# Far column gather: six-step staging ring that borrows the row one-hot buffer, with new near/far and part boundaries

A Trainium2 kernel in raw Bass, reviewed for correctness before it was run.

## The reference

~~~python
import numpy as np
import jax
import jax.numpy as jnp
def _softmax(x, axis=-1):
    return jax.nn.softmax(x, axis=axis)
def _gelu(x):
    return jax.nn.gelu(x, approximate=True)
def _silu(x):
    return jax.nn.silu(x)
def _sigmoid(x):
    return jax.nn.sigmoid(x)
def _layernorm(x, axis=-1, eps=1e-05):
    m = jnp.mean(x, axis=axis, keepdims=True)
    v = jnp.var(x, axis=axis, keepdims=True)
    return (x - m) / jnp.sqrt(v + eps)
def _scatter_add(tgt, idx, src, axis=0):
    return tgt.at[idx].add(src)
def _segment_sum(src, seg, n):
    return jax.ops.segment_sum(src, seg, n)
kernel_name = 'mk_gnn_preln_d1_gnn_r8_a7d820'
def setup_inputs(seed: int=0):
    np.random.seed(seed)
    _w = jnp.asarray
    def _rec_inputs():
        import jax
        import jax.numpy as jnp
        _gk = jax.random.key(seed)
        x = 1.875e-06 + 0.1 * jax.random.normal(jax.random.fold_in(_gk, 1), (18750, 64), jnp.float32)
        _s = jax.random.randint(jax.random.fold_in(_gk, 2), (150000,), 0, 18750, jnp.int32)
        _d = jax.random.randint(jax.random.fold_in(_gk, 3), (150000,), 0, 18750, jnp.int32)
        _loop = jnp.arange(18750, dtype=jnp.int32)
        src = jnp.concatenate([_s, _d, _loop])
        dst = jnp.concatenate([_d, _s, _loop])
        _o = jnp.argsort(dst, stable=True)
        src = src[_o]
        dst = dst[_o]
        edge_weight1 = jax.random.uniform(jax.random.fold_in(_gk, 12), (318750, 1), jnp.float32, 0.0, 0.999998)
        return (x, src, dst, edge_weight1)
    x, src, dst, edge_weight1 = _rec_inputs()
    def _L0_gnn_setup():
        import jax, jax.numpy as jnp
        import numpy as np
        GAMMA = -0.45
        ZETA = 1.05
        EPS_NOISE = 1e-07
        EPS_DEG = 1e-06
        N_NODES = 18750
        N_EDGES = 125000
        DIM = 64
        def _denoise_gcn_layer(x, row, col, noise, nbW, nbb, selfW, selfb, attW, attb):
            f1 = x[row]
            f2 = x[col]
            h1 = jax.nn.relu(f1 @ nbW + nbb)
            h2 = jax.nn.relu(f2 @ selfW + selfb)
            log_alpha = jnp.concatenate([h1, h2], axis=1) @ attW + attb
            u = jnp.clip(noise, EPS_NOISE, 1.0 - EPS_NOISE)
            gate = jax.nn.sigmoid(jnp.log(u) - jnp.log1p(-u) + log_alpha)
            mask = jnp.clip(gate * (ZETA - GAMMA) + GAMMA, 0.0, 1.0)[:, 0]
            rowsum = jax.ops.segment_sum(mask, row, num_segments=N_NODES) + EPS_DEG
            d_inv_sqrt = jnp.clip(rowsum ** (-0.5), 0.0, 10.0)
            vals = mask * d_inv_sqrt[row] * d_inv_sqrt[col]
            msg = vals[:, None] * f2
            return jax.ops.segment_sum(msg, row, num_segments=N_NODES)
        key = jax.random.key(seed)
        ks = jax.random.split(key, 16)
        features = jax.random.normal(ks[0], (N_NODES, DIM), dtype=jnp.float32) * 0.1
        row = jax.random.randint(ks[1], (N_EDGES,), 0, N_NODES, dtype=jnp.int32)
        col = jax.random.randint(ks[2], (N_EDGES,), 0, N_NODES, dtype=jnp.int32)
        noise0 = jax.random.uniform(ks[3], (N_EDGES, 1), dtype=jnp.float32)
        noise1 = jax.random.uniform(ks[4], (N_EDGES, 1), dtype=jnp.float32)
        s = 1.0 / np.sqrt(DIM)
        def lin(k, fan_in, fan_out):
            return jax.random.uniform(k, (fan_in, fan_out), jnp.float32, -s, s)
        params = {'nbW0': lin(ks[5], DIM, DIM), 'nbb0': jnp.zeros((DIM,), jnp.float32), 'selfW0': lin(ks[6], DIM, DIM), 'selfb0': jnp.zeros((DIM,), jnp.float32), 'attW0': lin(ks[7], 2 * DIM, 1), 'attb0': jnp.zeros((1,), jnp.float32), 'nbW1': lin(ks[8], DIM, DIM), 'nbb1': jnp.zeros((DIM,), jnp.float32), 'selfW1': lin(ks[9], DIM, DIM), 'selfb1': jnp.zeros((DIM,), jnp.float32), 'attW1': lin(ks[10], 2 * DIM, 1), 'attb1': jnp.zeros((1,), jnp.float32)}
        return dict(features=features, row=row, col=col, noise0=noise0, noise1=noise1, **params)
    _L0_gnn_all = _L0_gnn_setup()
    _L0_gnn_in = {k: v for k, v in _L0_gnn_all.items() if k in ('nbW0', 'nbb0', 'selfW0', 'selfb0', 'attW0', 'attb0', 'nbW1', 'nbb1', 'selfW1', 'selfb1', 'attW1', 'attb1')}
    del _L0_gnn_all
    return {'x': x, 'src': src, 'dst': dst, 'edge_weight1': edge_weight1, 'L0_gnn_nbW0': _L0_gnn_in['nbW0'], 'L0_gnn_nbb0': _L0_gnn_in['nbb0'], 'L0_gnn_selfW0': _L0_gnn_in['selfW0'], 'L0_gnn_selfb0': _L0_gnn_in['selfb0'], 'L0_gnn_attW0': _L0_gnn_in['attW0'], 'L0_gnn_attb0': _L0_gnn_in['attb0'], 'L0_gnn_nbW1': _L0_gnn_in['nbW1'], 'L0_gnn_nbb1': _L0_gnn_in['nbb1'], 'L0_gnn_selfW1': _L0_gnn_in['selfW1'], 'L0_gnn_selfb1': _L0_gnn_in['selfb1'], 'L0_gnn_attW1': _L0_gnn_in['attW1'], 'L0_gnn_attb1': _L0_gnn_in['attb1']}
def reference(x, src, dst, edge_weight1, L0_gnn_nbW0, L0_gnn_nbb0, L0_gnn_selfW0, L0_gnn_selfb0, L0_gnn_attW0, L0_gnn_attb0, L0_gnn_nbW1, L0_gnn_nbb1, L0_gnn_selfW1, L0_gnn_selfb1, L0_gnn_attW1, L0_gnn_attb1):
    import jax
    import jax.numpy as jnp
    def _L0_gnn_ref(features, row, col, noise0, noise1, nbW0, nbb0, selfW0, selfb0, attW0, attb0, nbW1, nbb1, selfW1, selfb1, attW1, attb1):
        import jax, jax.numpy as jnp
        import numpy as np
        GAMMA = -0.45
        ZETA = 1.05
        EPS_NOISE = 1e-07
        EPS_DEG = 1e-06
        N_NODES = 18750
        N_EDGES = 125000
        DIM = 64
        def _denoise_gcn_layer(x, row, col, noise, nbW, nbb, selfW, selfb, attW, attb):
            f1 = x[row]
            f2 = x[col]
            h1 = jax.nn.relu(f1 @ nbW + nbb)
            h2 = jax.nn.relu(f2 @ selfW + selfb)
            log_alpha = jnp.concatenate([h1, h2], axis=1) @ attW + attb
            u = jnp.clip(noise, EPS_NOISE, 1.0 - EPS_NOISE)
            gate = jax.nn.sigmoid(jnp.log(u) - jnp.log1p(-u) + log_alpha)
            mask = jnp.clip(gate * (ZETA - GAMMA) + GAMMA, 0.0, 1.0)[:, 0]
            rowsum = jax.ops.segment_sum(mask, row, num_segments=N_NODES) + EPS_DEG
            d_inv_sqrt = jnp.clip(rowsum ** (-0.5), 0.0, 10.0)
            vals = mask * d_inv_sqrt[row] * d_inv_sqrt[col]
            msg = vals[:, None] * f2
            return jax.ops.segment_sum(msg, row, num_segments=N_NODES)
        x0 = features
        x1 = _denoise_gcn_layer(x0, row, col, noise0, nbW0, nbb0, selfW0, selfb0, attW0, attb0)
        x2 = _denoise_gcn_layer(x1, row, col, noise1, nbW1, nbb1, selfW1, selfb1, attW1, attb1)
        return x0 + x1 + x2
    h = jnp.maximum(_layernorm(x, axis=-1), 0.0)
    x = x + _L0_gnn_ref(h, src, dst, edge_weight1, edge_weight1, L0_gnn_nbW0, L0_gnn_nbb0, L0_gnn_selfW0, L0_gnn_selfb0, L0_gnn_attW0, L0_gnn_attb0, L0_gnn_nbW1, L0_gnn_nbb1, L0_gnn_selfW1, L0_gnn_selfb1, L0_gnn_attW1, L0_gnn_attb1)
    return x
_drawn_inputs = setup_inputs
def setup_inputs(seed=0):
    import zlib
    import numpy as np
    out = dict(_drawn_inputs(seed))
    spreads = {'L0_gnn_nbb0': (0.0, 0.8),
     'L0_gnn_selfb0': (0.0, 0.8),
     'L0_gnn_nbb1': (0.0, 0.8),
     'L0_gnn_selfb1': (0.0, 0.8)}
    factors = {'L0_gnn_nbW0': 3.231,
     'L0_gnn_selfW0': 2.739,
     'L0_gnn_nbW1': 8.0,
     'L0_gnn_selfW1': 8.0,
     'L0_gnn_attW1': 8.0}
    for name, (base, spread) in spreads.items():
        noise = np.random.default_rng([zlib.crc32(name.encode()), seed]).standard_normal(out[name].shape)
        drawn = base * np.exp(spread * noise) if base else spread * noise
        out[name] = jnp.asarray(drawn.astype(out[name].dtype))
    for name, factor in factors.items():
        out[name] = (out[name] * factor).astype(out[name].dtype)
    return out
~~~

## The kernel before

This version passed the check below.

Parts that the change does not touch are left out, as marked.

~~~python
import concourse.bass as bass
from concourse import mybir
from contextlib import ExitStack
N, D, E = 18750, 64, 318750
P = 128
HI = -(-N // P)
NP = P * HI
CH = 8
SE = CH * P
RJ = 3
RP = -(-E // (SE * RJ))
NS = RP * RJ
NB = 144
NA = NS - NB
NLAST = 48
NC = NS * CH
RW = RJ * SE
PARTS = ((0, NA), (NA, NS - NLAST), (NS - NLAST, NS))
EP = NS * SE
PAD_ROW = NP
TABLE_ROWS = NP + P
GAMMA, ZETA = -0.45, 1.05
EPS_NOISE, EPS_DEG, EPS_LN = 1e-7, 1e-6, 1e-5
PIECES = 7
PH = HI // PIECES
PW = PH * D
YP = 3
YW = HI // YP * D
ZW = TABLE_ROWS * D // P // 8
GH = 3
NG = HI // GH
GP = PH // GH
assert HI % PIECES == 0 and PH % GH == 0 and GP % 2 == 1 and NA % 4 == 0 and NB % 4 == 0
def build(nc, x, src, dst, noise, params, out):
    f32, bf16, i32, u16 = mybir.dt.float32, mybir.dt.bfloat16, mybir.dt.int32, mybir.dt.uint16
    ALU, ACT, AX = mybir.AluOpType, mybir.ActivationFunctionType, mybir.AxisListType
    row_d = nc.dram_tensor("row_d", (EP,), u16).ap()
    rlo_d = nc.dram_tensor("rlo_d", (EP,), u16).ap()
    crel_d = nc.dram_tensor("crel_d", (EP,), u16).ap()
    a_d = [nc.dram_tensor(f"a_d{L}", (NP + 1, 1), f32).ap() for L in range(2)]
    base_d = nc.dram_tensor("base_d", (NS,), i32).ap()
    b_d = [nc.dram_tensor(f"b_d{L}", (NP, 3), bf16).ap() for L in range(2)]
    clo_d = nc.dram_tensor("clo_d", (EP,), u16).ap()
    acc_d = nc.dram_tensor("acc_d", (P, HI * D), f32).ap()
    y_d = [nc.dram_tensor(f"y_d{L}", (NP, D), f32).ap() for L in range(2)]
    tab_d = [[nc.dram_tensor(f"tab_d{L}_{k}", (TABLE_ROWS, D), f32).ap() for k in range(CH)] for L in range(2)]
    ctx = ExitStack()
    with ctx:
        def sb(name, shape, dt):
            return ctx.enter_context(nc.sbuf_tensor(name, shape, dt))
        def sem(name):
            return ctx.enter_context(nc.semaphore(name))
# ... lines 53 to 65 left out
        Z = sb("Z", [P, CH * (P + HI)], f32)
        G = sb("G", [P, 2, CH, D], f32)
# ... lines 68 to 75 left out
        W = [sb(f"W{L}", [D, 2 * D], f32) for L in range(2)]
# ... lines 77 to 85 left out
        arow = sb("arow", [P, 2, CH], f32)
        npid = sb("npid", [P, 1], f32)
        st = sb("st", [P, 2, PH], f32)
        eps = sb("eps", [P, 2], f32)
        dinv = sb("dinv", [P, HI], f32)
        ridx = sb("ridx", [P, 4, CH], i32)
        cidx = sb("cidx", [P, 2, CH], i32)
        cnt = sb("cnt", [P, CH], f32)
        dtmp = sb("dtmp", [P, CH], f32)
        psG = ctx.enter_context(nc.psum_tensor("psG", [P, 6, 512], f32))
        psR = ctx.enter_context(nc.psum_tensor("psR", [P, 2, 512], f32))
        bt = sb("bt", [P, HI, 3], bf16)
        bw = sb("bw", [P, 4, 4], bf16)
        yw = sb("yw", [P, 2, D], f32)
        bases = sb("bases", [1, NS], i32)
        span = sb("span", [P, 3, RJ], f32)
        wide = sb("wide", [P, 2], f32)
        local = sb("local", [P, 1], i32)
        OCb = Z[:, 0:SE].bitcast(bf16).rearrange("p (h n) -> p h n", h=2)
        dist = Z[:, SE:SE + SE // 2].bitcast(bf16)
        OC = Z[:, 0:2 * SE].rearrange("p (h n) -> p h n", h=2)
        junk = [t.rearrange("p (k n) -> p k n", k=CH) for t in
                (Sw[:, :, :, :].rearrange("p a k n -> p (a k n)")[:, 0:CH * HI], Z[:, 0:CH * HI])]
        junk2 = work[:, 4 * CH * D:4 * CH * D + SE].rearrange("p (k n) -> p k n", k=CH)
        Xs = Z[:, 1536:1536 + 2 * GH * D].rearrange("p (s n) -> p s n", s=2)
        hT = [Z[0:D, s * GH * P:(s + 1) * GH * P] for s in range(2)]
        rT = [Z[:, (2 + s) * GH * P:(3 + s) * GH * P] for s in range(2)]
        X = [work, cur]
        Y = [cur, work]
        A = [work[0:RP, i * RW:(i + 1) * RW] for i in range(3)]
        B = [cur[0:RP, i * RW:(i + 1) * RW] for i in range(3)]
        U = [t[0:RP, 0:RW // 2].bitcast(u16) for t in (logit, ga, gb, rowf)]
        OB = [t[:, 0:2 * CH * HI].rearrange("p (h k n) -> p h k n", h=2, k=CH) for t in Y]
        OAw = [t[:, 2400:2400 + 2 * SE].rearrange("p (h k n) -> p h k n", h=2, k=CH) for t in Y]
        OA = [t[:, 4480:4480 + SE].bitcast(bf16).rearrange("p (h n k) -> p h n k", h=2, k=CH) for t in Y]
# ... lines 121 to 129 left out
        s_lo = [sem("s_lo_r"), sem("s_lo_c")]
        s_oh = [sem("s_oh_r"), sem("s_oh_c")]
        s_g = [sem("s_g_r"), sem("s_g_c")]
        s_sel = [sem("s_sel_r"), sem("s_sel_c")]
        s_ob = sem("s_ob")
        s_oab, s_acm, s_R = sem("s_oab"), sem("s_acm"), sem("s_R")
        s_y, s_yd = sem("s_y"), sem("s_yd")
        s_oaw, s_own = sem("s_oaw"), sem("s_own")
        s_dist, s_z, s_sg, s_ai, s_gc = (sem(n) for n in ("s_dist", "s_z", "s_sg", "s_ai", "s_gc"))
        s_ar = [sem("s_ar0"), sem("s_ar1")]
        s_at, s_atd = sem("s_at"), sem("s_atd")
        s_span, s_wide, s_local, s_basd, s_bases, s_bt, s_btd = (sem(n) for n in ("s_span", "s_wide", "s_local", "s_basd", "s_bases", "s_bt", "s_btd"))
        s_rl, s_cb, s_bw, s_cb2, s_yw = ([sem(f"{n}{h}") for h in range(2)] for n in ("s_rl", "s_cb", "s_bw", "s_cb2", "s_yw"))
        s_fb = [sem(f"s_fb{v}") for v in range(2)]
        s_fw = [sem(f"s_fw{u}") for u in range(4)]
        s_oc, s_ge, s_gev = sem("s_oc"), sem("s_ge"), sem("s_gev")
        s_zero = [sem("s_zero0"), sem("s_zero1")]
        s_rb = [sem("s_rb0"), sem("s_rb1")]
        s_cnt, s_idx, s_sw, s_pm, s_mo = (sem(n) for n in ("s_cnt", "s_idx", "s_sw", "s_pm", "s_mo"))
        s_gat = [sem("s_gat0"), sem("s_gat1")]
        s_tab = [sem(f"s_tab{k}") for k in range(CH)]
        s_tl = [sem(f"s_tl{k}") for k in range(4)]
        s_accl, s_fin = sem("s_accl"), sem("s_fin")
        s_add, s_piece, s_outd = sem("s_add"), sem("s_piece"), sem("s_outd")
        def slot(u):
            return u % GP % 2
        def lag(u):
            return 1 if u % GP == 0 else 2
        def wait(eng, semaphore, value):
            if not isinstance(value, int) or value > 0:
                eng.wait_ge(semaphore, value)
        def steps(eng, first, end, body):
            body(first)
            with eng.Fori(first + 1, end - 1) as i:
                body(i)
            body(end - 1)
        def far_bc(u):
            return (row_bc, lo_bc)[u // 2][:, u % 2, :]
        def rows_dma(eng, dram, tile, width, total, semaphore):
            full = total // width
            cut = full // 16 * 16
            for a, b in ((0, cut), (cut, full)):
                eng.dma_start(tile[a:b, 0:width], dram[a * width:b * width].rearrange("(p f) -> p f", f=width)).then_inc(semaphore, 16)
            rest = total - full * width
            eng.dma_start(tile[full:full + 1, 0:rest], dram[full * width:total].rearrange("(p f) -> p f", p=1)).then_inc(semaphore, 16)
        xv = x.rearrange("n d -> (n d)")
        block = ctx.enter_context(nc.Block())
        @block.sync
        def _(sp):
            sp.wait_ge(s_pad, 1)
# ... lines 180 to 219 left out
            for L in range(2):
                base = L * NS
                sp.wait_ge(s_bt, L + 1)
                sp.dma_start(b_d[L].rearrange("(p f) o -> p (f o)", p=P), bt[:, :, :].rearrange("p f o -> p (f o)")).then_inc(s_btd, 16)
                sp.wait_ge(s_btd, 16 * (L + 1))
                sp.wait_ge(s_at, L + 1)
                sp.dma_start(a_d[L][0:NP, :].rearrange("(p f) o -> p (f o)", p=P), at[:, :]).then_inc(s_atd, 16)
                sp.dma_start(a_d[L][NP:NP + 1, :], zero[0:1, 0:1]).then_inc(s_atd, 16)
                def load_lo(i):
                    for t, d in enumerate((rlo_d, clo_d)):
                        wait(sp, s_oh[t], base + i)
                        sp.dma_start(lo_bc[:, t, :], d[bass.ds(i * SE, SE)].rearrange("(o f) -> o f", o=1).to_broadcast([P, SE])).then_inc(s_lo[t], 16)
                def load_cols_local(i):
                    later = not isinstance(i, int) or i > NA // 4
                    for v, pair in enumerate((row_bc, lo_bc)):
                        t = i * 4 + 2 * v
                        if later:
                            sp.wait_ge(s_oh[1], base + t - 2)
                        sp.dma_start(pair[:, :, :].rearrange("p h e -> p (h e)"),
                                     crel_d[bass.ds(t * SE, 2 * SE)].rearrange("(o f) -> o f", o=1).to_broadcast([P, 2 * SE])).then_inc(s_fb[v], 16)
                        if later:
                            sp.wait_ge(s_g[1], base + t - 3)
                        sp.dma_start(bw[:, 2 * v, 0:3], b_d[L][bass.ds(window(t), P), :]).then_inc(s_fw[2 * v], 16)
                def load_lo_local(i):
                    for h in range(2):
                        t = i * 2 + h
                        wait(sp, s_oh[0], L * NA + t - 1)
                        sp.dma_start(lo_bc[:, h, :], spread(rlo_d, t)).then_inc(s_rl[h], 16)
                        wait(sp, s_oh[1], base + t - 1)
                        sp.dma_start(row_bc[:, h, :], spread(crel_d, t)).then_inc(s_cb[h], 16)
                        wait(sp, s_g[1], base + t - 1)
                        sp.dma_start(bw[:, h, 0:3], b_d[L][bass.ds(window(t), P), :]).then_inc(s_bw[h], 16)
                with sp.If(is_local):
                    steps(sp, 0, NA // 2, load_lo_local)
                    sp.wait_ge(s_oh[0], NA * (L + 1))
                    sp.wait_ge(s_oh[1], base + NA)
                    sp.wait_ge(s_g[1], base + NA)
                    steps(sp, NA // 4, NS // 4, load_cols_local)
                with sp.Else():
                    steps(sp, 0, NS, load_lo)
                def store_y():
                    for p_ in range(YP):
                        a, b = p_ * YW, (p_ + 1) * YW
                        sp.wait_ge(s_y, L * YP + p_ + 1)
                        sp.dma_start(y_d[L].rearrange("(p f) d -> p (f d)", p=P)[:, a:b], Y[L][:, a:b]).then_inc(s_yd, 16)
                    sp.wait_ge(s_yd, 16 * YP * (L + 1))
                def load_row(i):
                    for h in range(2):
                        wait(sp, s_sw, base + i * 2 + h - 1)
                        sp.dma_start(row_bc[:, h, :], row_d[bass.ds((i * 2 + h) * SE, SE)].rearrange("(o f) -> o f", o=1).to_broadcast([P, SE])).then_inc(s_rb[h], 16)
                def load_row_local(i):
                    for h in range(2):
                        t = i * 2 + h
                        wait(sp, s_sw, base + t - 1)
                        sp.dma_start(row_bc[:, h, :], spread(row_d, t)).then_inc(s_rb[h], 16)
                        wait(sp, s_oc, base + t - 1)
                        sp.dma_start(lo_bc[:, h, :], spread(crel_d, t)).then_inc(s_cb2[h], 16)
                        if isinstance(i, int) and i == 0 and h == 0:
                            store_y()
                        wait(sp, s_ge, base + t - 1)
                        sp.dma_start(yw[:, h, :], y_d[L][bass.ds(window(t), P), :]).then_inc(s_yw[h], 16)
                with sp.If(is_local):
                    sp.wait_ge(s_oh[1], base + NS)
                    if L == 0:
                        load_row_local(0)
# ... lines 285 to 302 left out
                def load_piece(i):
                    for k in range(CH):
                        wait(sp, s_add, (L * PIECES + i) * CH + k - 3)
                        t = tab_d[L][k][0:NP, :].rearrange("(p f) d -> p (f d)", p=P)
                        sp.dma_start(work[:, (k % 4) * PW:(k % 4 + 1) * PW], t[:, bass.ds(i * PW, PW)]).then_inc(s_tl[k % 4], 16)
# ... lines 308 to 312 left out
        def _(pool):
            pool.iota(iota[:, :], [[1, HI]], base=0, channel_multiplier=0, allow_small_or_imprecise_dtypes=True).then_inc(s_const, 1)
            pool.iota(pid[:, :], [[0, 1]], base=0, channel_multiplier=1, allow_small_or_imprecise_dtypes=True).then_inc(s_const, 1)
            pool.iota(npid[:, :], [[0, 1]], base=0, channel_multiplier=-1, allow_small_or_imprecise_dtypes=True).then_inc(s_const, 1)
            pool.iota(trash[:, :], [[0, 1]], base=NP, channel_multiplier=1, allow_small_or_imprecise_dtypes=True).then_inc(s_const, 1)
            pool.memset(ident[:, :], 0.0).then_inc(s_const, 1)
            pool.memset(earlier[:, :], 1.0).then_inc(s_const, 1)
# ... lines 320 to 331 left out
            for L in range(2):
# ... lines 333 to 337 left out
                def keep(i, h):
                    pool.wait_ge(s_ar[h], (mine // 2 + i + 1) * 16 * CH)
                    pool.tensor_copy(ga[:, bass.ds((i * 2 + h + NA) * CH, CH)], arow[:, h, :]).then_inc(s_gc, 1)
                def fetch(i, last=False):
                    for h in range(2):
                        pool.wait_ge(s_ai, mine + i * 2 + h + 1)
# ... lines 344 to 364 left out
                def add_messages(t, u):
                    pool.wait_ge(s_mo, base + t + 1)
                    for k in range(CH):
                        wait(pool, s_tab[k], (base + t) * 16)
                        pool.nop(nofuse=True)
                        pool.indirect_dma_start(
                            out=tab_d[L][k], out_offset=bass.IndirectOffsetOnAxis(ap=ridx[:, u, k:k + 1], axis=0),
                            in_=Mo[:, u, k, :], in_offset=None, compute_op=ALU.add).then_inc(s_tab[k], 16)
                def body_local(i):
                    for u in range(4):
# ... lines 375 to 395 left out
        def _(act):
# ... lines 397 to 408 left out
            for L in range(2):
                base = L * NS
                def stage(p_, u):
                    n = L * NG + p_ * GP + u
                    wait(act, s_T, n + 1 - lag(u))
                    act.activation(Xs[:, slot(u), :], X[L][:, bass.ds((p_ * GP + u) * (GH * D), GH * D)], ACT.Copy).then_inc(s_stg, 1)
                def transposed(p_, u):
                    n = L * NG + p_ * GP + u
                    act.wait_ge(s_T, n + 1)
                    wait(act, s_mm, n + 1 - lag(u))
                    act.activation(hT[slot(u)], psG[0:D, slot(u), 0:GH * P], ACT.Copy).then_inc(s_hT, 1)
                def hidden(p_, u):
                    n = L * NG + p_ * GP + u
                    act.wait_ge(s_mm, n + 1)
                    wait(act, s_sm, n + 1 - lag(u))
                    act.activation(rT[slot(u)], psG[:, 2 + slot(u), 0:GH * P], ACT.Relu, bias=bias[L][:, 0:1]).then_inc(s_rT, 1)
                def keep_ab(p_, u):
                    g = p_ * GP + u
                    act.wait_ge(s_sm, L * NG + g + 1)
                    act.activation(ab[:, bass.ds(g * GH, GH), :].rearrange("p h t -> p (h t)"),
                                   psG[:, 4 + slot(u), 0:2 * GH], ACT.Copy).then_inc(s_ab, 1)
                def node_piece(p_):
                    last = isinstance(p_, int) and p_ == PIECES - 1
                    for u in range(GP):
                        if not last and u == GP - 2:
                            if L == 0:
                                deviations(p_ + 1)
                            act.wait_ge(s_xp, L * PIECES + p_ + 2)
                        if not (last and u >= GP - 2):
                            stage(p_, u + 2)
# ... lines 439 to 441 left out
                        if not isinstance(p_, int) or p_ * GP + u > 0:
                            keep_ab(p_, u - 1)
                act.wait_ge(s_xp, L * PIECES + 1)
                stage(0, 0)
                stage(0, 1)
# ... lines 447 to 449 left out
                def col_one_hot(i):
                    for h in range(2):
                        t = i * 2 + h
                        act.wait_ge(s_cb[h], (L * NA // 2 + i + 1) * 16)
                        wait(act, s_oh[1], base + t)
                        act.activation(dist, row_bc[:, h, :], ACT.Abs, bias=npid[:, 0:1]).then_inc(s_dist, 1)
                        act.wait_ge(s_dist, L * NA + t + 1)
                        wait(act, s_g[1], base + t - 1)
                        act.activation(OCb[:, h, :], dist, ACT.Relu, bias=1.0, scale=-1.0).then_inc(s_oh[1], 1)
                with act.If(is_local):
                    steps(act, 0, NA // 2, col_one_hot)
                with act.Else():
                    act.nop()
                def weigh(i):
                    for h in range(2):
                        t = i * 2 + h
                        act.wait_ge(s_oab, base + t + 1)
                        wait(act, s_acm, base + t - 1)
                        for k in range(CH - 1):
                            act.activation(OAw[L][:, h, k, :], OA[L][:, h, :, k], ACT.Copy,
                                           scale=ga[:, bass.ds(t * CH + k, 1)]).then_inc(s_oaw, 1)
                def load_windows(i):
                    for u in (1, 3):
                        t = i * 4 + u
                        if not isinstance(i, int) or i > NA // 4:
                            act.wait_ge(s_g[1], base + t - 3)
                        first = act.value_load(bases[0:1, bass.ds(t, 1)], min_val=0, max_val=NP - P)
                        act.dma_start(bw[:, u, 0:3], b_d[L][bass.ds(first, P), :]).then_inc(s_fw[u], 16)
                for part, (a, b) in enumerate(PARTS):
                    if part == 1:
                        with act.If(is_local):
                            act.wait_ge(s_g[1], base + NA)
                            steps(act, NA // 4, NS // 4, load_windows)
                        with act.Else():
                            act.nop()
                    act.wait_ge(s_z, len(PARTS) * L + part + 1)
                    act.activation(gb[:, a * CH:b * CH], ga[:, a * CH:b * CH], ACT.Sigmoid).then_inc(s_sg, 1)
                    act.wait_ge(s_mask, len(PARTS) * L + part + 1)
                    steps(act, a // 2, b // 2, weigh)
                act.wait_ge(s_v2a, 2 + PIECES + L)
                act.activation(dinv[:, :], abr[:, 0, :], ACT.Sqrt).then_inc(s_a2v, 1)
                def messages(t, u):
                    act.wait_ge(s_pm, base + t + 1)
                    for k in range(CH):
                        wait(act, s_tab[k], (base + t - 3) * 16)
                    act.activation(Mo[:, u, :, :].rearrange("p k d -> p (k d)"), psG[:, u % 2, :], ACT.Copy).then_inc(s_mo, 1)
                def body(i):
                    for u in range(4):
                        messages(i * 4 + u, u)
                def body_local(i):
                    for u in range(4):
                        t, h = i * 4 + u, u % 2
                        act.wait_ge(s_ge, base + t + 1)
                        wait(act, s_pm, base + t - 1)
                        act.activation(G[:, h, :, :].rearrange("p k d -> p (k d)"), psG[:, 2 + h, :], ACT.Copy).then_inc(s_gev, 1)
                        messages(t, u)
                with act.If(is_local):
# ... lines 507 to 519 left out
            act.dma_start(flat[full * HI * D:N * D].rearrange("(p f) -> p f", p=1), cur[full:full + 1, 0:tail]).then_inc(s_outd, 16)
            act.wait_ge(s_outd, 16 * (2 * PIECES + 1))
        @block.vector
        def _(dve):
# ... lines 524 to 563 left out
            for a, d in enumerate(dest):
                dv = d[:, :].rearrange("q (p j k) -> q j k p", j=RJ, k=CH)
                for j in range(RJ):
                    for kk in range(2):
# ... lines 568 to 570 left out
                        dve.tensor_copy(dv[:, j, 4 * kk:4 * kk + 4, :],
                                        psG[:, n % 6, 0:4 * RP].rearrange("q (k p) -> q k p", k=4)).then_inc(s_tpe, 1)
                        n += 1
            dve.wait_ge(s_tpe, n)
# ... lines 575 to 579 left out
            dve.wait_ge(s_wide, 1)
            dve.tensor_scalar(local[:, :], wide[:, 1:2], float(P - 1), None, ALU.is_le).then_inc(s_local, 1)
            dve.wait_ge(s_local, 1)
            is_local = dve.value_load(local[0:1, 0:1], min_val=0, max_val=1)
# ... lines 584 to 588 left out
            for p_ in range(PIECES):
# ... lines 590 to 600 left out
                link(dve.tensor_tensor(piece(work), piece(work), s0.unsqueeze(2).to_broadcast([P, PH, D]), ALU.mult))
                dve.tensor_scalar(piece(work), piece(work), 0.0, None, ALU.max).then_inc(s_xp, 1)
                dve.wait_ge(s_xp, p_ + 1)
                link(dve.tensor_tensor(piece(cur), piece(cur), piece(work), ALU.add))
            dve.sem_inc(s_acc, 1)
            for L in range(2):
# ... lines 607 to 617 left out
                def one_hot(t, i):
                    dve.wait_ge(s_lo[t], (base + i + 1) * 16)
                    wait(dve, s_g[t], base + i)
                    dve.tensor_scalar(ones_lo[:, t, :], lo_bc[:, t, :], pid[:, 0:1], None, ALU.is_equal).then_inc(s_oh[t], 1)
                def select(t, i):
                    dve.wait_ge(s_g[t], base + i + 1)
                    wait(dve, s_sel[t], base + i)
                    for k in range(CH):
# ... lines 626 to 630 left out
                    ins.then_inc(s_sel[t], 1)
                def gather(i, last=False):
                    one_hot(1, i)
                    select(0, i)
# ... lines 635 to 637 left out
                def row_one_hot(i, h):
                    dve.wait_ge(s_rl[h], (L * NA // 2 + i + 1) * 16)
                    wait(dve, s_g[0], L * NA + i * 2 + h - 1)
                    dve.tensor_scalar(ones_lo[:, h, :], lo_bc[:, h, :], pid[:, 0:1], None, ALU.is_equal).then_inc(s_oh[0], 1)
                def gather_local(i, last=False):
                    for h in range(2):
                        t = i * 2 + h
                        if not (last and h == 1):
                            row_one_hot(i + h, 1 - h)
                        dve.wait_ge(s_g[0], L * NA + t + 1)
                        wait(dve, s_sel[0], L * NA + t)
                        for k in range(CH):
                            c = t * CH + k
                            ins = dve.scalar_tensor_tensor(
                                junk[0][:, k, :], iota[:, :], hif[:, bass.ds(c, 1)],
                                psG[:, 3 * h + k // 3, (k % 3) * HI:(k % 3 + 1) * HI], ALU.is_equal, ALU.mult,
                                accum_out=ga[:, bass.ds(c, 1)])
                        ins.then_inc(s_sel[0], 1)
                        col_values(t, psR[:, 0, 0:3 * CH])
                def col_values(t, parts):
                    dve.wait_ge(s_g[1], base + t + 1)
                    dve.tensor_reduce(gb[:, bass.ds(t * CH, CH)], parts.rearrange("p (k m) -> p k m", m=3), AX.X, ALU.add).then_inc(s_sel[1], 1)
                def gather_cols(i, last=False):
                    for u in range(4):
                        if not (last and u == 3):
                            far_one_hot(i + (u + 1) // 4, (u + 1) % 4)
                        col_values(i * 4 + u, psG[:, u % 2, 0:3 * CH])
                def far_one_hot(i, u):
                    dve.wait_ge(s_fb[u // 2], (i - NA // 4 + L * NB // 4 + 1) * 16)
                    wait(dve, s_g[1], base + i * 4 + u - 1)
                    dve.tensor_scalar(OCb[:, u % 2, :], far_bc(u), pid[:, 0:1], None, ALU.is_equal).then_inc(s_oh[1], 1)
                with dve.If(is_local):
                    row_one_hot(0, 0)
                    gather_local(0)
                    with dve.Fori(1, NA // 2 - 1) as i:
                        gather_local(i)
                    gather_local(NA // 2 - 1, True)
                    dve.wait_ge(s_sel[0], NA * (L + 1))
                    dve.wait_ge(s_sel[1], base + NA)
                with dve.Else():
                    one_hot(0, 0)
                    with dve.Fori(0, NS - 1) as i:
                        gather(i)
                    gather(NS - 1, True)
                    dve.wait_ge(s_sel[0], base + NS)
                    dve.wait_ge(s_sel[1], base + NS)
# ... lines 684 to 691 left out
                def scatter(i):
                    for h in range(2):
                        t = i * 2 + h
                        wait(dve, s_acm, base + t - 1)
                        dve.tensor_tensor(OA[L][:, h, :, :], iota8[:, :, :],
                                          lof[:, bass.ds(t * CH, CH)].unsqueeze(1).to_broadcast([P, P, CH]), ALU.is_equal).then_inc(s_oab, 1)
                        dve.tensor_tensor(OB[L][:, h, :, :], iota[:, :].unsqueeze(1).to_broadcast([P, CH, HI]),
                                          hif[:, bass.ds(t * CH, CH)].unsqueeze(2).to_broadcast([P, CH, HI]), ALU.is_equal).then_inc(s_ob, 1)
                        dve.wait_ge(s_oab, base + t + 1)
                        dve.tensor_scalar(OAw[L][:, h, CH - 1, :], OA[L][:, h, :, CH - 1], ga[:, bass.ds(t * CH + CH - 1, 1)],
                                          None, ALU.mult).then_inc(s_own, 1)
                if L == 0:
                    dve.wait_ge(s_accd, 16)
                mask(0, *PARTS[0])
                steps(dve, 0, NA // 2, scatter)
                with dve.If(is_local):
                    far_one_hot(NA // 4, 0)
                    gather_cols(NA // 4)
                    with dve.Fori(NA // 4 + 1, NS // 4 - 1) as i:
                        gather_cols(i)
                    gather_cols(NS // 4 - 1, True)
                    dve.wait_ge(s_sel[1], base + NS)
                with dve.Else():
                    dve.nop()
                for part in (1, 2):
                    a, b = PARTS[part]
                    with dve.If(is_local):
                        dve.wait_ge(s_gc, NB * L + b - NA)
                    with dve.Else():
                        dve.nop()
                    mask(part, a, b)
                    steps(dve, a // 2, b // 2, scatter)
                dve.wait_ge(s_R, L + 1)
                dve.tensor_scalar(abr[:, 0, :], psR[:, 1, 0:HI], EPS_DEG, None, ALU.add).then_inc(s_v2a, 1)
                dve.wait_ge(s_a2v, 3 + PIECES + L)
                link(dve.reciprocal(abr[:, 1, :], dinv[:, :]))
                link(dve.tensor_scalar(dinv[:, :], abr[:, 1, :], 0.0, 10.0, ALU.max, ALU.min))
# ... lines 729 to 736 left out
                def body(i, by_window):
                    for u in range(4):
# ... lines 739 to 754 left out
                        if by_window:
                            dve.wait_ge(s_cb2[h], (base // 2 + i * 2 + u // 2 + 1) * 16)
                            wait(dve, s_ge, base + t - 1)
                            dve.tensor_scalar(OC[:, h, :], lo_bc[:, h, :], pid[:, 0:1], None, ALU.is_equal).then_inc(s_oc, 1)
                        wait(dve, s_pm, base + t - 1)
                        for k in range(CH):
# ... lines 761 to 767 left out
                def combine(i):
                    S = work[:, 4 * PW:5 * PW]
                    C = cur[:, bass.ds(i * PW, PW)]
# ... lines 771 to 773 left out
                    for k in range(CH):
                        n = (L * PIECES + i) * CH + k
                        dve.wait_ge(s_tl[k % 4], 16 * ((L * PIECES + i) * 2 + k // 4 + 1))
                        T = work[:, (k % 4) * PW:(k % 4 + 1) * PW]
                        if k == 0:
                            if L == 0:
                                dve.wait_ge(s_xp, PIECES + i)
                            dve.tensor_copy(S, T).then_inc(s_add, 1)
                        else:
# ... lines 783 to 796 left out
        def _(pe):
# ... lines 798 to 813 left out
            for L in range(2):
# ... lines 815 to 830 left out
                def node_piece(p_):
                    for u in range(GP):
# ... lines 833 to 836 left out
                        wait(pe, s_rT, n + 1 - lag(u))
                        pe.matmul(psG[:, 2 + slot(u), 0:GH * P], W[L][:, :], hT[slot(u)], start=True, stop=True).then_inc(s_mm, 1)
                        if not isinstance(p_, int) or p_ * GP + u > 0:
                            scores(p_, u - 1)
# ... lines 841 to 845 left out
                def gather(i):
                    for t in range(2):
                        pe.wait_ge(s_oh[t], base + i + 1)
                        wait(pe, s_sel[t], base + i)
                        for k in range(CH):
                            for m in range(3):
                                ins = pe.matmul(psG[:, 3 * t + k // 3, (k % 3) * HI:(k % 3 + 1) * HI],
                                                ones_lo[:, t, k * P:(k + 1) * P], abs3[:, m, t, :], start=m == 0, stop=m == 2)
                        ins.then_inc(s_g[t], 1)
                def col_parts(t, h, b_window, out_of, waited):
                    pe.wait_ge(s_oh[1], base + t + 1)
                    wait(pe, s_sel[1], base + t + 1 - waited)
                    for k in range(CH):
                        ins = pe.matmul(out_of[:, 3 * k:3 * k + 3], OCb[:, h, k * P:(k + 1) * P], b_window, start=True, stop=True)
                    ins.then_inc(s_g[1], 1)
                def gather_local(i):
                    for h in range(2):
                        t = i * 2 + h
                        pe.wait_ge(s_oh[0], L * NA + t + 1)
                        wait(pe, s_sel[0], L * NA + t - 1)
                        for k in range(CH):
                            for m in range(3):
                                ins = pe.matmul(psG[:, 3 * h + k // 3, (k % 3) * HI:(k % 3 + 1) * HI],
                                                ones_lo[:, h, k * P:(k + 1) * P], abs3[:, m, 0, :], start=m == 0, stop=m == 2)
                        ins.then_inc(s_g[0], 1)
                        pe.wait_ge(s_bw[h], (L * NA // 2 + i + 1) * 16)
                        col_parts(t, h, bw[:, h, 0:3], psR[:, 0, :], 1)
                def gather_cols(i):
                    for u in range(4):
                        pe.wait_ge(s_fw[u], (i - NA // 4 + L * NB // 4 + 1) * 16)
                        col_parts(i * 4 + u, u % 2, bw[:, u, 0:3], psG[:, u % 2, :], 2)
                def scatter(i):
                    for h in range(2):
                        t = i * 2 + h
                        pe.wait_ge(s_ob, base + t + 1)
                        for k in range(CH):
                            if k < CH - 1:
                                pe.wait_ge(s_oaw, (base + t) * (CH - 1) + k + 1)
                            else:
                                pe.wait_ge(s_own, base + t + 1)
                            ins = pe.matmul(psR[:, 1, 0:HI], OAw[L][:, h, k, :], OB[L][:, h, k, :], start=False, stop=False)
                        ins.then_inc(s_acm, 1)
                with pe.If(is_local):
                    steps(pe, 0, NA // 2, gather_local)
                with pe.Else():
                    steps(pe, 0, NS, gather)
                pe.matmul(psR[:, 1, 0:HI], zero[:, 0:P], zero[:, 0:HI], start=True, stop=False)
                steps(pe, 0, NA // 2, scatter)
                with pe.If(is_local):
                    pe.wait_ge(s_sel[0], NA * (L + 1))
                    steps(pe, NA // 4, NS // 4, gather_cols)
                with pe.Else():
                    pe.nop()
                steps(pe, NA // 2, NS // 2, scatter)
                pe.matmul(psR[:, 1, 0:HI], zero[:, 0:P], zero[:, 0:HI], start=False, stop=True).then_inc(s_R, 1)
                def body(i, by_window):
                    for h in range(2):
                        t = i * 2 + h
                        if by_window:
                            pe.wait_ge(s_oc, base + t + 1)
                            pe.wait_ge(s_yw[h], (base // 2 + i + 1) * 16)
                            wait(pe, s_gev, base + t - 1)
                            for k in range(CH):
                                ins = pe.matmul(psG[:, 2 + h, k * D:(k + 1) * D], OC[:, h, k * P:(k + 1) * P], yw[:, h, :], start=True, stop=True)
                            ins.then_inc(s_ge, 1)
                            pe.wait_ge(s_gev, base + t + 1)
# ... lines 912 to 922 left out
_PARAMS = ['nbW', 'nbb', 'selfW', 'selfb', 'attW', 'attb']
_INS = ['x', 'src', 'dst', 'edge_weight1'] + [f'L0_gnn_{p}{L}' for L in range(2) for p in _PARAMS]
def kernel(**inputs):
# ... lines 926 to 931 left out
    for name in _INS:
        a = _np.ascontiguousarray(inputs[name])
        arrays[f"in_{name}_dram"] = a
        args.append(nc.dram_tensor(f"in_{name}_dram", a.shape, _mybir.dt.from_np(a.dtype), kind="ExternalInput").ap())
    out = nc.dram_tensor("out_0_dram", (N, D), _mybir.dt.float32, kind="ExternalOutput").ap()
# ... lines 937 to 940 left out
~~~

## The change

The far half of the per-edge column gather used to stage index broadcasts and node windows four steps ahead. The change stages six, by using `ones_lo`, idle once the near row gather is done, as a third pair of index buffers beside `row_bc` and `lo_bc`, and by widening `bw` and the semaphores `s_fb` and `s_fw` to match. The near/far split moves to 174 and 138 steps; both are multiples of six. The last masked part shrinks to 24 steps, so less scatter work is left behind the final fetches.

~~~diff
--- before.py
+++ after.py
@@ -9,11 +9,12 @@
 SE = CH * P
 RJ = 3
 RP = -(-E // (SE * RJ))
 NS = RP * RJ
-NB = 144
+NB = 138
 NA = NS - NB
-NLAST = 48
+FAR = 6
+NLAST = 24
 NC = NS * CH
 RW = RJ * SE
 PARTS = ((0, NA), (NA, NS - NLAST), (NS - NLAST, NS))
 EP = NS * SE
@@ -29,9 +30,9 @@
 ZW = TABLE_ROWS * D // P // 8
 GH = 3
 NG = HI // GH
 GP = PH // GH
-assert HI % PIECES == 0 and PH % GH == 0 and GP % 2 == 1 and NA % 4 == 0 and NB % 4 == 0
+assert HI % PIECES == 0 and PH % GH == 0 and GP % 2 == 1 and NA % FAR == 0 and NB % FAR == 0 and NA % 2 == 0 and NLAST % 2 == 0
 def build(nc, x, src, dst, noise, params, out):
     f32, bf16, i32, u16 = mybir.dt.float32, mybir.dt.bfloat16, mybir.dt.int32, mybir.dt.uint16
     ALU, ACT, AX = mybir.AluOpType, mybir.ActivationFunctionType, mybir.AxisListType
     row_d = nc.dram_tensor("row_d", (EP,), u16).ap()
@@ -94,9 +95,9 @@
         dtmp = sb("dtmp", [P, CH], f32)
         psG = ctx.enter_context(nc.psum_tensor("psG", [P, 6, 512], f32))
         psR = ctx.enter_context(nc.psum_tensor("psR", [P, 2, 512], f32))
         bt = sb("bt", [P, HI, 3], bf16)
-        bw = sb("bw", [P, 4, 4], bf16)
+        bw = sb("bw", [P, FAR, 4], bf16)
         yw = sb("yw", [P, 2, D], f32)
         bases = sb("bases", [1, NS], i32)
         span = sb("span", [P, 3, RJ], f32)
         wide = sb("wide", [P, 2], f32)
@@ -139,10 +140,10 @@
         s_ar = [sem("s_ar0"), sem("s_ar1")]
         s_at, s_atd = sem("s_at"), sem("s_atd")
         s_span, s_wide, s_local, s_basd, s_bases, s_bt, s_btd = (sem(n) for n in ("s_span", "s_wide", "s_local", "s_basd", "s_bases", "s_bt", "s_btd"))
         s_rl, s_cb, s_bw, s_cb2, s_yw = ([sem(f"{n}{h}") for h in range(2)] for n in ("s_rl", "s_cb", "s_bw", "s_cb2", "s_yw"))
-        s_fb = [sem(f"s_fb{v}") for v in range(2)]
-        s_fw = [sem(f"s_fw{u}") for u in range(4)]
+        s_fb = [sem(f"s_fb{v}") for v in range(FAR // 2)]
+        s_fw = [sem(f"s_fw{u}") for u in range(FAR)]
         s_oc, s_ge, s_gev = sem("s_oc"), sem("s_ge"), sem("s_gev")
         s_zero = [sem("s_zero0"), sem("s_zero1")]
         s_rb = [sem("s_rb0"), sem("s_rb1")]
         s_cnt, s_idx, s_sw, s_pm, s_mo = (sem(n) for n in ("s_cnt", "s_idx", "s_sw", "s_pm", "s_mo"))
@@ -162,10 +163,9 @@
             body(first)
             with eng.Fori(first + 1, end - 1) as i:
                 body(i)
             body(end - 1)
-        def far_bc(u):
-            return (row_bc, lo_bc)[u // 2][:, u % 2, :]
+        far_bc = (row_bc[:, :, :], lo_bc[:, :, :], ones_lo[:, :, :].bitcast(u16))
         def rows_dma(eng, dram, tile, width, total, semaphore):
             full = total // width
             cut = full // 16 * 16
             for a, b in ((0, cut), (cut, full)):
@@ -229,17 +229,17 @@
                     for t, d in enumerate((rlo_d, clo_d)):
                         wait(sp, s_oh[t], base + i)
                         sp.dma_start(lo_bc[:, t, :], d[bass.ds(i * SE, SE)].rearrange("(o f) -> o f", o=1).to_broadcast([P, SE])).then_inc(s_lo[t], 16)
                 def load_cols_local(i):
-                    later = not isinstance(i, int) or i > NA // 4
-                    for v, pair in enumerate((row_bc, lo_bc)):
-                        t = i * 4 + 2 * v
+                    later = not isinstance(i, int) or i > NA // FAR
+                    for v, pair in enumerate(far_bc):
+                        t = i * FAR + 2 * v
                         if later:
-                            sp.wait_ge(s_oh[1], base + t - 2)
-                        sp.dma_start(pair[:, :, :].rearrange("p h e -> p (h e)"),
+                            sp.wait_ge(s_oh[1], base + t - FAR + 2)
+                        sp.dma_start(pair.rearrange("p h e -> p (h e)"),
                                      crel_d[bass.ds(t * SE, 2 * SE)].rearrange("(o f) -> o f", o=1).to_broadcast([P, 2 * SE])).then_inc(s_fb[v], 16)
                         if later:
-                            sp.wait_ge(s_g[1], base + t - 3)
+                            sp.wait_ge(s_g[1], base + t - FAR + 1)
                         sp.dma_start(bw[:, 2 * v, 0:3], b_d[L][bass.ds(window(t), P), :]).then_inc(s_fw[2 * v], 16)
                 def load_lo_local(i):
                     for h in range(2):
                         t = i * 2 + h
@@ -253,9 +253,10 @@
                     steps(sp, 0, NA // 2, load_lo_local)
                     sp.wait_ge(s_oh[0], NA * (L + 1))
                     sp.wait_ge(s_oh[1], base + NA)
                     sp.wait_ge(s_g[1], base + NA)
-                    steps(sp, NA // 4, NS // 4, load_cols_local)
+                    sp.wait_ge(s_g[0], NA * (L + 1))
+                    steps(sp, NA // FAR, NS // FAR, load_cols_local)
                 with sp.Else():
                     steps(sp, 0, NS, load_lo)
                 def store_y():
                     for p_ in range(YP):
@@ -468,19 +469,19 @@
                         for k in range(CH - 1):
                             act.activation(OAw[L][:, h, k, :], OA[L][:, h, :, k], ACT.Copy,
                                            scale=ga[:, bass.ds(t * CH + k, 1)]).then_inc(s_oaw, 1)
                 def load_windows(i):
-                    for u in (1, 3):
-                        t = i * 4 + u
-                        if not isinstance(i, int) or i > NA // 4:
-                            act.wait_ge(s_g[1], base + t - 3)
+                    for u in range(1, FAR, 2):
+                        t = i * FAR + u
+                        if not isinstance(i, int) or i > NA // FAR:
+                            act.wait_ge(s_g[1], base + t - FAR + 1)
                         first = act.value_load(bases[0:1, bass.ds(t, 1)], min_val=0, max_val=NP - P)
                         act.dma_start(bw[:, u, 0:3], b_d[L][bass.ds(first, P), :]).then_inc(s_fw[u], 16)
                 for part, (a, b) in enumerate(PARTS):
                     if part == 1:
                         with act.If(is_local):
                             act.wait_ge(s_g[1], base + NA)
-                            steps(act, NA // 4, NS // 4, load_windows)
+                            steps(act, NA // FAR, NS // FAR, load_windows)
                         with act.Else():
                             act.nop()
                     act.wait_ge(s_z, len(PARTS) * L + part + 1)
                     act.activation(gb[:, a * CH:b * CH], ga[:, a * CH:b * CH], ACT.Sigmoid).then_inc(s_sg, 1)
@@ -657,16 +658,16 @@
                 def col_values(t, parts):
                     dve.wait_ge(s_g[1], base + t + 1)
                     dve.tensor_reduce(gb[:, bass.ds(t * CH, CH)], parts.rearrange("p (k m) -> p k m", m=3), AX.X, ALU.add).then_inc(s_sel[1], 1)
                 def gather_cols(i, last=False):
-                    for u in range(4):
-                        if not (last and u == 3):
-                            far_one_hot(i + (u + 1) // 4, (u + 1) % 4)
-                        col_values(i * 4 + u, psG[:, u % 2, 0:3 * CH])
+                    for u in range(FAR):
+                        if not (last and u == FAR - 1):
+                            far_one_hot(i + (u + 1) // FAR, (u + 1) % FAR)
+                        col_values(i * FAR + u, psG[:, u % 2, 0:3 * CH])
                 def far_one_hot(i, u):
-                    dve.wait_ge(s_fb[u // 2], (i - NA // 4 + L * NB // 4 + 1) * 16)
-                    wait(dve, s_g[1], base + i * 4 + u - 1)
-                    dve.tensor_scalar(OCb[:, u % 2, :], far_bc(u), pid[:, 0:1], None, ALU.is_equal).then_inc(s_oh[1], 1)
+                    dve.wait_ge(s_fb[u // 2], (i - NA // FAR + L * NB // FAR + 1) * 16)
+                    wait(dve, s_g[1], base + i * FAR + u - 1)
+                    dve.tensor_scalar(OCb[:, u % 2, :], far_bc[u // 2][:, u % 2, :], pid[:, 0:1], None, ALU.is_equal).then_inc(s_oh[1], 1)
                 with dve.If(is_local):
                     row_one_hot(0, 0)
                     gather_local(0)
                     with dve.Fori(1, NA // 2 - 1) as i:
@@ -704,13 +705,13 @@
                     dve.wait_ge(s_accd, 16)
                 mask(0, *PARTS[0])
                 steps(dve, 0, NA // 2, scatter)
                 with dve.If(is_local):
-                    far_one_hot(NA // 4, 0)
-                    gather_cols(NA // 4)
-                    with dve.Fori(NA // 4 + 1, NS // 4 - 1) as i:
+                    far_one_hot(NA // FAR, 0)
+                    gather_cols(NA // FAR)
+                    with dve.Fori(NA // FAR + 1, NS // FAR - 1) as i:
                         gather_cols(i)
-                    gather_cols(NS // 4 - 1, True)
+                    gather_cols(NS // FAR - 1, True)
                     dve.wait_ge(s_sel[1], base + NS)
                 with dve.Else():
                     dve.nop()
                 for part in (1, 2):
@@ -870,11 +871,11 @@
                         ins.then_inc(s_g[0], 1)
                         pe.wait_ge(s_bw[h], (L * NA // 2 + i + 1) * 16)
                         col_parts(t, h, bw[:, h, 0:3], psR[:, 0, :], 1)
                 def gather_cols(i):
-                    for u in range(4):
-                        pe.wait_ge(s_fw[u], (i - NA // 4 + L * NB // 4 + 1) * 16)
-                        col_parts(i * 4 + u, u % 2, bw[:, u, 0:3], psG[:, u % 2, :], 2)
+                    for u in range(FAR):
+                        pe.wait_ge(s_fw[u], (i - NA // FAR + L * NB // FAR + 1) * 16)
+                        col_parts(i * FAR + u, u % 2, bw[:, u, 0:3], psG[:, u % 2, :], 2)
                 def scatter(i):
                     for h in range(2):
                         t = i * 2 + h
                         pe.wait_ge(s_ob, base + t + 1)
@@ -892,9 +893,9 @@
                 pe.matmul(psR[:, 1, 0:HI], zero[:, 0:P], zero[:, 0:HI], start=True, stop=False)
                 steps(pe, 0, NA // 2, scatter)
                 with pe.If(is_local):
                     pe.wait_ge(s_sel[0], NA * (L + 1))
-                    steps(pe, NA // 4, NS // 4, gather_cols)
+                    steps(pe, NA // FAR, NS // FAR, gather_cols)
                 with pe.Else():
                     pe.nop()
                 steps(pe, NA // 2, NS // 2, scatter)
                 pe.matmul(psR[:, 1, 0:HI], zero[:, 0:P], zero[:, 0:HI], start=False, stop=True).then_inc(s_R, 1)
~~~

## The check

The check is the build for the chip, then a run in the instruction-level simulator with its race detector on. The run must end, and the outputs must be finite and agree with the reference within bounds. The ways it can end:

A. it passes
B. a data race: two accesses to the same memory (SBUF, PSUM or DRAM) that nothing orders, a PSUM bank conflict among them
C. a semaphore race: a wait that different increments can meet, or an increment or clear that is not ordered with a wait and can change what the wait sees
D. deadlock or hang: instructions wait on each other for ever, whether the build finds the cycle, the simulator stops, or the run times out
E. NaN or inf turns up in an output or on the way
F. wrong values: finite, but they differ from the reference by more than the check allows
G. a read of memory that was never written or still holds another tile's data, or an access out of bounds
H. the build refuses the kernel: no space, an operand or instruction that the hardware rules do not allow, or a check of the builder such as low-precision accumulation
I. the chip stops the program with an error

## The review, before the run

**Numbers.** `NS` = 312, `NB` = 138, `NA` = 174, `FAR` = 6. `NA // FAR` = 29, `NS // FAR` = 52 and `NB // FAR` = 23 are all exact. `PARTS` is (0,174), (174,288), (288,312), all even, so the scatter and weigh trips are 0–87, 87–144 and 144–156 on DVE and ACT, and PE's scatter trips are 0–87 and 87–156. Near counts such as `L * NA // 2` give 87. On Pool, `mine // 2` should be 69 if `mine` is `L * NB`.

**`ones_lo` as third index buffer (the riskiest part).** DVE writes it in `row_one_hot`, PE reads it in the near gather, and now SP overwrites it by DMA.
- Before the first far load, SP waits `s_oh[0] >= NA * (L + 1)`, so all near DVE writes are done. The new `sp.wait_ge(s_g[0], NA * (L + 1))` means all PE reads are done too. Without that second wait there would be a race.
- DVE's later reads wait on `s_fb[2]`.
- In layer 1, `row_one_hot` writes it again. By then DVE has waited for every far load and for `s_sel[1]` at `base + NS`, which follows every far one-hot through PE.
- Dtype: it multiplies the three-part `abs3`, a split that makes sense only in bf16. The `bitcast(u16)` should therefore keep [P, 2, SE], and `"p h e -> p (h e)"` still merges. Its declaration is not shown.

**Reuse of index pairs.** Pair v holds t and t+1, with t = 6i + 2v, and last held t−6 and t−5. The load needs one-hot t−5 done, a count of `base + t - 4`. The code waits `base + t - FAR + 2`, which is equal.

**Reuse of `bw`.** Slot u last served t−6, so `s_g[1]` must reach `base + t - 5`. SP and ACT both wait `base + t - FAR + 1`. The first trip skips this wait, but both engines have already waited `s_g[1] >= base + NA`, which covers the near use of slots 0 and 1 and layer 0's use of all six.

**`s_fb` and `s_fw` counts.** Each has one producer: SP for all `s_fb` and even `s_fw`, ACT for odd `s_fw`. There is one DMA per slot per trip, 23 per layer. DVE and PE wait `(i - 29 + 23L + 1) * 16`. The next DMA on a semaphore is issued only after its consumer has moved on, so two never share one in flight.

**One-hot and PSUM double buffers.** 6 is even, so u % 2 equals t % 2. `far_one_hot` waits `s_g[1] >= base + t - 1`, which frees `OCb` from step t−2. `col_parts` with `waited` = 2 waits `s_sel[1] >= base + t - 1`, so `psG` bank t % 2 has been read. The near row gather's use of those banks is closed by `pe.wait_ge(s_sel[0], NA * (L + 1))`.

**Loops.** DVE runs 29, 30–50, 51. `steps` gives SP, ACT and PE the same trips. The lookahead `i + (u + 1) // FAR` reaches i+1 only at u = 5, and the last trip skips it.

**Deadlock.** Every SP or ACT wait names a step at least five back, whose loads came earlier in both queues. ACT finishes `weigh` for part 0 before `load_windows`, and PE finishes scatter 0–86 before `gather_cols`, so no cycle forms.

**Parts 1 and 2.** DVE waits `s_gc` for 114, then 138, per layer. Pool's `keep` gives one increment per far step. `mask` runs after `s_sel[1]` reaches `base + NS`.

**After the far phase.** SP waits `s_oh[1] >= base + NS` before reusing `row_bc` and `lo_bc`.

**Resources and numerics.** `bw` grows by 16 bytes per partition and there are three more semaphores; about eighty are visible, against the 256 on the core, of which some are reserved. Six steps move from fetched values to the three-part bf16 product that the near steps already use.

**Least trust.** The left-out Pool `fetch` driver and `mask` might assume a multiple of four or a fixed part width. The visible parts index in pairs (`i * 2 + h`), so 69 trips should fit. A hidden user of `ones_lo` during the far phase would be a race.

A 0.88, B 0.04, C 0.01, D 0.02, E 0.005, F 0.015, G 0.005, H 0.02, I 0.005

Forecast: A

## The result

The version passed the check.

## Which parts matter

Each of these was run through the same check:

- the change without its part at lines 98 to 144 (from `bw = sb("bw", [P, 4, 4], bf16)`) of the kernel before: was refused by the build ("IndexError: list index out of range /   line 177, in build: @block.sync /   line 258, in _: steps(sp, NA // FAR, NS // FAR, load_cols_local)")
- the change without its part at lines 482 to 668 (from `steps(act, NA // 4, NS // 4, load_windows)`) of the kernel before: was refused by the build ("IndexError: For AP AP { tensor: Py(0x7f36180489a0), offset: Int(0), ap: BoxedI64Pairs([[312, 1], [1, 312]]), const_val: None, runtime_checks: RuntimeChecks(None), dep_tracking_offset: None }, index DynSlice(start=RuntimeValue(val=BinaryOp(left=RuntimeValue(val=BinaryOp(left=RuntimeValue(val=RegisterHandles(handles=(RegisterHandle(name="Activation_Activation_steps_fori_5999_i_snap_6002", engine=Activation),)), min_val=44, max_val=76, guaranteed_mod_val=0, out_of_modulus=1), right=RuntimeValue(val=6, min_val=6, max_val=6, guaranteed_mod_val=0, out_of_modul")

## Why

The version passed, and the printed lines account for the risky places as follows. With `NS` = 312 and `NB` = 138, `NA` is 174. The far trips are therefore 29 to 51, 23 per layer, and cover steps 174 to 311 exactly.

**The borrowed buffer.** In the local branch DVE writes `ones_lo` in `row_one_hot` and PE reads it in the near gather. SP then overwrites it as the third entry of `far_bc`. SP first waits for `s_oh[0]` at `NA * (L + 1)`, which covers the writes, and then runs `sp.wait_ge(s_g[0], NA * (L + 1))`, which covers the reads. In the other direction, layer 1's `row_one_hot` follows `dve.wait_ge(s_sel[1], base + NS)` of layer 0. That count is reached only after every far one-hot has passed through PE and back to DVE.

The new `s_g[0]` wait may not be the only protection. SP already waits `s_g[1]` at `base + NA`, and PE issues the last near column matmuls after the last near row matmuls. The Trainium skill's page on TensorE says matmuls complete in program order. No run removes the wait, so its necessity is not settled.

**Refilling an index pair.** With t = 6i + 2v, the pair last held steps t−6 and t−5. Both one-hots are done when `s_oh[1]` reaches `base + t - 4`, which is what `base + t - FAR + 2` gives. One less would cover only step t−6, so the DMA could overwrite the half that DVE is still reading for step t−5 (not run). Keeping the old `t - 2` would only have waited longer (not run).

**Refilling a window.** Slot u last served step t−6, which is finished when `s_g[1]` reaches `base + t - 5`. SP and ACT both wait `base + t - FAR + 1`. The first trip skips this wait, but both engines have already waited `s_g[1]` at `base + NA`. That covers layer 0's use of all six slots and the near use of slots 0 and 1.

**Double buffers further on.** Six is even, so u % 2 still equals t % 2 for `OCb` and the `psG` banks. The `s_g[1]` wait in `far_one_hot` and `waited` = 2 in `col_parts` still describe the same two-deep rings. An odd `FAR` would break that parity at each trip boundary (not run).

**Semaphore counts.** Each `s_fb` and `s_fw` gets one DMA per trip, 23 per layer. DVE and PE wait `(i - NA // FAR + L * NB // FAR + 1) * 16`, which starts at 16 in layer 0 and at 384 in layer 1. The next DMA on a semaphore is issued only after its earlier consumer has moved on, so two are never in flight on one semaphore.

**Part boundaries.** Parts end at 174, 288 and 312, all even, and scatter and weigh work in pairs. DVE waits for 114 and then 138 of `s_gc` in layer 0.

**What the left-out parts show.** Both runs were refused at build with an IndexError, so they show that the sizes and trip limits must move together.
- With the old four-slot declarations, `s_fb` has two entries while `far_bc` has three. The refusal inside `load_cols_local` ("list index out of range") fits `s_fb[2]`.
- With the middle group of edits missing, ACT still loops over `NA // 4` to `NS // 4`. The register in the message runs from 44 to 76 and is multiplied by 6, so its upper values index far past the 312 entries of `bases`.

Neither run tests an ordering edge. The printed lines also do not show which side of `is_local` the check's data took, nor the left-out driver of Pool's `fetch`.

## On a chip

The pass gives no timing, so nothing shown says whether six staged steps are faster than four on a chip. The Trainium skill's page on DMA warns that two DMAs in flight on one semaphore can satisfy a wait early. The code avoids this for `s_fb` and `s_fw`, because each refill waits for a consumer that had already waited for the earlier DMA.

## The review in hindsight

The forecast was right. The deciding steps were the exact counts for the two rings: step t−5 must be one-hotted before an index pair is refilled, and step t−6 gathered before a window is refilled. Both were matched to the new waits. Following `ones_lo` from DVE to PE to SP and back to DVE in layer 1 closed the largest risk as far as the printed lines show.

One statement is stronger than the code supports: "Without that second wait there would be a race." SP already waits `s_g[1]` at `base + NA`, and in `gather_local` each step's column matmuls follow its row matmuls on PE. With matmuls completing in program order, that older wait may cover the row reads too. No run decides whether the race detector would accept it, so the sentence should have been left open. The forecast does not depend on it.

## What to carry to other kernels

When a staging ring is deepened, recompute each refill wait from the step the slot last held, and check that the first trip's skipped wait is covered by an earlier one. Change the array sizes, the semaphore lists and every engine's trip limits together: here both runs with a part left out were refused at build by an index out of range. When an idle buffer is borrowed, find the wait that ends its old writes, the wait that ends its old reads, and the wait that protects its next use in the following layer.
